# A change to a kernel

A Trainium2 kernel in Tile for eight cores. Each change is traced through the code before it is run; then its result is given, and at the end why.

## The inputs

From the reference program:

~~~python
kernel_name = 'mk_cond_seq_d1_seqx_r4_a1ac83'
~~~

The reference program's inputs, by name, type and shape, before any split over the cores:

~~~text
x: bfloat16 [8, 512, 256]
cond_1024: bfloat16 [8, 256]
L0_cond_ln1_w: bfloat16 [256]
L0_cond_ln1_b: bfloat16 [256]
L0_cond_ln2_w: bfloat16 [256]
L0_cond_ln2_b: bfloat16 [256]
L0_cond_wq: bfloat16 [256, 256]
L0_cond_bq: bfloat16 [256]
L0_cond_wk: bfloat16 [256, 256]
L0_cond_bk: bfloat16 [256]
L0_cond_wv: bfloat16 [256, 256]
L0_cond_bv: bfloat16 [256]
L0_cond_wo: bfloat16 [256, 256]
L0_cond_bo: bfloat16 [256]
L0_cond_wt_attn: bfloat16 [256, 512]
L0_cond_bt_attn: bfloat16 [512]
L0_cond_wt_ffn: bfloat16 [256, 512]
L0_cond_bt_ffn: bfloat16 [512]
L0_cond_w1: bfloat16 [256, 1024]
L0_cond_b1: bfloat16 [1024]
L0_cond_w2: bfloat16 [1024, 256]
L0_cond_b2: bfloat16 [256]
~~~

## The kernel

This version passes the check below.

~~~python
import numpy as np
from contextlib import ExitStack
from concourse import bass, mybir, masks
from concourse.libnrt import PhysicalAddress, logical_to_physical_core_id
from concourse.kernels.custom_comms.operand import get_peer_info
DT = mybir.dt
BF = DT.bfloat16
F32 = DT.float32
AF = mybir.ActivationFunctionType
OP = mybir.AluOpType
AX = mybir.AxisListType
ET = mybir.EngineType
P = "L0_cond_"
EPS = 1e-5
def input_shard_spec():
    return {
        "x": (("core_a", "core_b", "hbm"), None, None),
        "cond_1024": (("core_a", "core_b", "hbm"), None),
    }
def chip_cores(arm):
    base = arm.logical - arm.logical % 8
    return arm.logical % 8, [
        PhysicalAddress.from_phys(logical_to_physical_core_id(base + r, arm.node_id_4), node_id=arm.node_id_4)
        for r in range(8)
    ]
def kernel(tc, ins, outs):
    nc = tc.nc
    out = outs[0]
    W = {k[len(P):]: v for k, v in ins.items() if k.startswith(P)}
    with ExitStack() as es:
        const = es.enter_context(tc.sbuf_pool(name="const", bufs=1))
        work = es.enter_context(tc.sbuf_pool(name="work", bufs=2))
        ppool = es.enter_context(tc.sbuf_pool(name="ppool", bufs=14))
        pS = es.enter_context(tc.psum_pool(name="pS", bufs=2))
        pE = es.enter_context(tc.psum_pool(name="pE", bufs=3))
        pO = es.enter_context(tc.psum_pool(name="pO", bufs=1))
        es.enter_context(tc.manual_schedule())
        every = const.tile([128, 8, 4, 256], BF, name="every")
        def row(ap, n):
            return ap[:].rearrange("(a b) -> a b", b=n)
        def wide(nm, c, d):
            t = const.tile([128, c, d], BF, name="w_" + nm)
            return t, W[nm][:, :].rearrange("(c p) d -> p c d", p=128)
        x = const.tile([128, 4, 256], BF, name="x")
        crows = const.tile([2, 128], BF, name="crows")
        rows = const.tile([8, 128], BF, name="rows")
        rows2 = const.tile([18, 128], BF, name="rows2")
        qkrows = const.tile([8, 128], BF, name="qkrows")
        b1rows = const.tile([8, 128], BF, name="b1rows")
        brow = const.tile([1, 256], BF, name="brow")
        b2b = const.tile([128, 256], BF, name="b2b")
        rowoff = {}
        for base, lst in ((2, (("ln1_w", 2), ("ln1_b", 2), ("bt_attn", 4))),
                          (10, (("ln2_w", 2), ("ln2_b", 2), ("bt_ffn", 4), ("b1", 8), ("bv", 2)))):
            for nm, k in lst:
                rowoff[nm] = (base, k)
                base += k
        def load_row(eng, nm):
            o, k = rowoff[nm]
            t, o = (rows, o - 2) if o < 10 else (rows2, o - 10)
            eng.dma_start(out=t[o:o + k, :], in_=row(W[nm], 128))
        def load_qk(eng, i, nm):
            eng.dma_start(
                out=qkrows[4 * i:4 * i + 4, :].rearrange("g (j e) -> g j e", e=32)[:, :, 1:17],
                in_=W[nm][:].rearrange("(g j e) -> g j e", g=4, e=16))
        wta, wta_d = wide("wt_attn", 2, 512)
        w_q, wq_d = wide("wq", 2, 256)
        w_k, wk_d = wide("wk", 2, 256)
        wv, wv_d = wide("wv", 2, 256)
        wo, wo_d = wide("wo", 2, 256)
        wtf, wtf_d = wide("wt_ffn", 2, 512)
        w1, w1_d = wide("w1", 2, 1024)
        w2, w2_d = wide("w2", 8, 256)
        dummy = const.tile([128, 512], BF, name="dummy")
        nc.vector.memset(dummy[:], 0.0)
        nc.vector.memset(qkrows[:], 0.0)
        epsc = const.tile([128, 1], F32, name="epsc")
        nc.vector.memset(epsc[:], EPS)
        xsrc = ins["x"][0, :, :].rearrange("(p t) d -> p t d", t=4)
        nc.sync.dma_start(out=x[:, 0:2, :], in_=xsrc[:, 0:2, :])
        nc.scalar.dma_start(out=x[:, 2:4, :], in_=xsrc[:, 2:4, :])
        ident = const.tile([128, 128], BF, name="ident")
        masks.make_identity(nc, ident[:])
        nc.gpsimd.dma_start(out=w_k[:], in_=wk_d)
        nc.sync.dma_start(out=crows[:], in_=ins["cond_1024"][0, :].rearrange("(a b) -> a b", b=128))
        nc.scalar.dma_start(out=wta[:], in_=wta_d)
        load_row(nc.sync, "bt_attn")
        load_row(nc.sync, "ln1_w")
        load_row(nc.sync, "ln1_b")
        nc.gpsimd.dma_start(out=w_q[:], in_=wq_d)
        nc.scalar.preload_act_table_set("natural_log_exp_and_others")
        load_qk(nc.gpsimd, 1, "bk")
        load_qk(nc.gpsimd, 0, "bq")
        kadd = const.tile([128, 4], F32, name="kadd")
        nc.gpsimd.memset(kadd[:], 0.0)
        for j in range(4):
            nc.gpsimd.memset(kadd[32 * j:32 * j + 1, :], 1.0)
        wqp = const.tile([128, 2, 16, 32], BF, name="wqp")
        wkp = const.tile([128, 2, 16, 32], BF, name="wkp")
        nc.vector.memset(wkp[:], 0.0)
        nc.vector.memset(wqp[:], 0.0)
        ones = const.tile([1, 128], BF, name="ones")
        nc.vector.memset(ones[:], 1.0)
        for c in range(2):
            nc.gpsimd.tensor_copy(wkp[:, c, :, 1:17], w_k[:, c, :].rearrange("p (h e) -> p h e", e=16))
        for c in range(2):
            nc.gpsimd.tensor_copy(wqp[:, c, :, 1:17], w_q[:, c, :].rearrange("p (h e) -> p h e", e=16))
        nms = []
        for i in range(4):
            t = const.tile([128, 4, 32], BF, name=f"nm{i}")
            nc.gpsimd.memset(t[:], 0.0)
            nms.append(t)
        vaug = const.tile([128, 4, 16, 17], BF, name="vaug")
        nc.gpsimd.memset(vaug[:, :, :, 16:17], 1.0)
        cc = es.enter_context(tc.collective(replica_groups=[list(range(8))], shared_outs=[every[:]], sems=4))
        nc.sync.dma_start(out=wv[:], in_=wv_d)
        for nm in ("bt_ffn", "ln2_w", "ln2_b", "bv", "b1"):
            load_row(nc.sync, nm)
        nc.sync.dma_start(out=wtf[:], in_=wtf_d)
        nc.sync.dma_start(out=wo[:], in_=wo_d)
        nc.sync.dma_start(out=brow[:], in_=row(W["bo"], 256))
        nc.sync.dma_start(out=w1[:], in_=w1_d)
        nc.sync.dma_start(out=w2[:], in_=w2_d)
        nc.sync.dma_start(out=b1rows[:], in_=row(W["b1"], 128))
        nc.sync.dma_start(out=b2b[:], in_=W["b2"][:].partition_broadcast(128))
        vec = const.tile([128, 28], F32, name="vec")
        vecb = const.tile([128, 28], BF, name="vecb")
        qkb = const.tile([128, 8], F32, name="qkb")
        def col(nm):
            o, k = rowoff[nm]
            return vec[:, o:o + k]
        def modvec_pe(wt, nm, ps=None):
            if ps is None:
                ps = pE.tile([128, 4], F32, name="ps_t" + nm, tag="E")
            for j in range(4):
                for c in range(2):
                    nc.tensor.matmul(ps[:, j:j + 1], wt[:, c, j * 128:(j + 1) * 128], vecb[:, c:c + 1], start=(c == 0), stop=(c == 1))
            return ps
        def modvec_dve(ps, btname, wname, bname, nm, between=lambda: None):
            u = const.tile([128, 4], F32, name="u" + nm)
            nc.vector.tensor_add(u[:], ps[:, 0:4], col(btname))
            between()
            A = const.tile([128, 2], F32, name="A" + nm)
            B = const.tile([128, 2], F32, name="B" + nm)
            nc.vector.scalar_tensor_tensor(A[:], u[:, 2:4], 1.0, col(wname), op0=OP.add, op1=OP.mult)
            nc.vector.scalar_tensor_tensor(B[:], u[:, 2:4], 1.0, col(bname), op0=OP.add, op1=OP.mult)
            nc.vector.tensor_add(B[:], B[:], u[:, 0:2])
            return A, B
        OM = pO.tile([128, 512], F32, name="OM")
        def warm_s(n):
            ps = pS.tile([128, 2, 512], F32, name="S", tag="S")
            for _ in range(n):
                nc.tensor.matmul(ps[:, 0, :], dummy[:, 0:128], dummy[:], start=True, stop=True)
        def warm(n):
            for _ in range(n):
                S = pS.tile([128, 2, 512], F32, name="S", tag="S")
                nc.tensor.matmul(S[:, 0, :], dummy[:, 0:128], dummy[:], start=True, stop=True)
        z = const.tile([128, 4, 256], BF, name="z")
        st = const.tile([128, 4, 6], F32, name="st1")
        mv = const.tile([128, 4, 2], F32, name="mv1")
        rs = const.tile([128, 4], F32, name="rs1")
        for t in range(4):
            nc.vector.bn_stats(st[:, t, :], x[:, t, :])
        for t in range(4):
            nc.vector.bn_aggr(mv[:, t, :], st[:, t, :])
        warm(8)
        ps_c = pE.tile([128, 2], BF, name="ps_c", tag="E")
        nc.tensor.transpose(ps_c[:], crows[:, :], ident[0:2, 0:2])
        nc.scalar.copy(vecb[:, 0:2], ps_c[:])
        nc.scalar.activation(rs[:], mv[:, :, 1], AF.Ln, bias=epsc[:, 0:1])
        nc.scalar.activation(rs[:], rs[:], AF.Exp, scale=-0.5)
        ps1 = modvec_pe(wta, "1")
        warm(2)
        ps_r = pE.tile([128, 8], BF, name="ps_r", tag="E")
        nc.tensor.transpose(ps_r[:], rows[:, :], ident[0:8, 0:8])
        def zt(t):
            nc.vector.tensor_scalar(z[:, t, :], x[:, t, :], mv[:, t, 0:1], rs[:, t:t + 1], op0=OP.subtract, op1=OP.mult)
        zt(0)
        zt(1)
        nc.vector.tensor_copy(vec[:, 2:10], ps_r[:])
        zt(2)
        A1, B1 = modvec_dve(ps1, "bt_attn", "ln1_w", "ln1_b", "1", lambda: zt(3))
        ps_q = pS.tile([128, 8], BF, name="ps_q", tag="S")
        nc.tensor.transpose(ps_q[:], qkrows[:, :], ident[0:8, 0:8])
        nc.scalar.copy(qkb[:], ps_q[:])
        xnT = const.tile([128, 2, 512], BF, name="xnT")
        zT = [pE.tile([128, 512], BF, name=f"zT{c}", tag="E") for c in range(2)]
        for t in range(4):
            for c in range(2):
                nc.tensor.transpose(zT[c][:, t * 128:(t + 1) * 128], z[:, t, c * 128:(c + 1) * 128], ident[:])
        nc.vector.tensor_scalar(xnT[:, 0, :], zT[0][:], A1[:, 0:1], B1[:, 0:1], op0=OP.mult, op1=OP.add)
        nc.scalar.activation(xnT[:, 1, :], zT[1][:], AF.Identity, bias=B1[:, 1:2], scale=A1[:, 1:2])
        nc.gpsimd.tensor_add(qkb[:, 4:8], qkb[:, 4:8], kadd[:])
        warm(3)
        qT = [const.tile([128, 512], BF, name=f"qT{i}") for i in range(4)]
        kT = [const.tile([128, 512], BF, name=f"kT{i}") for i in range(4)]
        def proj(which, hg, eng, t0=0, t1=4):
            wp, lst, off = (wqp, qT, 0) if which == "q" else (wkp, kT, 4)
            ts_ = slice(t0 * 128, t1 * 128)
            ps = pE.tile([128, 512], F32, name="ps_qk", tag="E")
            for c in range(2):
                nc.tensor.matmul(ps[:, ts_], wp[:, c, 4 * hg:4 * hg + 4, :].rearrange("p h e -> p (h e)"), xnT[:, c, ts_], start=(c == 0), stop=(c == 1))
            bias = qkb[:, off + hg:off + hg + 1]
            if eng == "a":
                nc.scalar.activation(lst[hg][:, ts_], ps[:, ts_], AF.Identity, bias=bias)
            else:
                nc.vector.tensor_scalar_add(lst[hg][:, ts_], ps[:, ts_], bias)
        def vproj(half):
            ps = pE.tile([128, 2, 256], F32, name="ps_v", tag="E")
            for i in range(2):
                kt = 2 * half + i
                for c in range(2):
                    nc.tensor.matmul(ps[:, i, :], xnT[:, c, kt * 128:(kt + 1) * 128], wv[:, c, :], start=(c == 0), stop=(c == 1))
            nc.scalar.copy(vaug[:, 2 * half:2 * half + 2, :, 0:16], ps[:].rearrange("p k (h e) -> p k h e", e=16))
        proj("q", 0, "v", 0, 1)
        proj("k", 0, "a", 0, 2)
        proj("k", 0, "v", 2, 4)
        proj("q", 1, "v", 0, 1)
        proj("k", 1, "a")
        xb = const.tile([128, 4, 256], F32, name="xb")
        L = {}
        def late1():
            ps = OM[:, 0:9].bitcast(BF)
            nc.tensor.transpose(ps, rows2[:, :], ident[0:18, 0:18])
            nc.scalar.copy(vecb[:, 10:28], ps)
            nc.scalar.copy(vec[:, 10:28], ps)
        def late2():
            modvec_pe(wtf, "2", OM[:, 0:4])
        def late3():
            L["AB2"] = modvec_dve(OM[:, 0:4], "bt_ffn", "ln2_w", "ln2_b", "2")
            L["A2s"] = const.tile([128, 2], F32, name="A2s")
            nc.gpsimd.tensor_scalar_mul(L["A2s"][:], L["AB2"][0][:], 1.0 / 16)
        def late4():
            ps = OM[:, 0:256]
            o = rowoff["bv"][0]
            for c in range(2):
                nc.tensor.matmul(ps, vecb[:, o + c:o + c + 1].to_broadcast([128, 128]), wo[:, c, :], start=(c == 0), stop=False)
            nc.tensor.matmul(ps, ones[:, :], brow[:, :], start=False, stop=True)
            bob = const.tile([128, 256], F32, name="bob")
            nc.scalar.copy(bob[:], ps)
            for t in range(4):
                nc.gpsimd.tensor_add(xb[:, t, :], bob[:], x[:, t, :])
        x1 = const.tile([128, 4, 256], F32, name="x1")
        x1b = const.tile([128, 4, 256], F32, name="x1b")
        x2T = const.tile([128, 2, 512], BF, name="x2T")
        hT = const.tile([128, 8, 512], BF, name="hT")
        y = const.tile([128, 4, 256], BF, name="y")
        O = OM[:, 0:272].rearrange("p (h e) -> p h e", e=17)
        mT = OM[:, 272:400]
        Pb, Q2 = {}, {}
        flip = {}
        def pair(p):
            u = p // 2
            return u // 4, u % 4, 2 * ((p % 2) ^ flip[u])
        def s_pe(p):
            qt, hg, j0 = pair(p)
            S = pS.tile([128, 2, 512], F32, name="S", tag="S")
            for i in range(2):
                r = slice(32 * (j0 + i), 32 * (j0 + i) + 17)
                nc.tensor.matmul(S[:, i, :], qT[hg][r, qt * 128:(qt + 1) * 128], kT[hg][r, :], start=True, stop=True)
            return S
        def s_max(p, S):
            qt, hg, j0 = pair(p)
            nc.vector.tensor_reduce(nms[hg][:, j0:j0 + 2, 0], S[:], axis=AX.X, op=OP.max, negate=True)
        def shift(u):
            qt, hg = u // 4, u % 4
            nc.tensor.matmul(mT, nms[hg][:].rearrange("p j e -> p (j e)"), ident[:], start=True, stop=False)
            nc.tensor.matmul(mT, ident[:], qT[hg][:, qt * 128:(qt + 1) * 128], start=False, stop=True)
            q2 = work.tile([128, 128], BF, name="q2", bufs=4)
            nc.scalar.copy(q2[:], mT)
            Q2[u] = q2
        Et = {}
        def scoresT_pe(p, wide=False):
            qt, hg, j0 = pair(p)
            if wide:
                ps = pS.tile([128, 2, 4, 128], F32, name="Ew", tag="S")
                Et[p] = ps, [ps[:, i] for i in range(2)]
            else:
                Et[p] = None, [pE.tile([128, 4, 128], F32, name="E", tag="E")[:] for i in range(2)]
            for kt in range(4):
                for i in range(2):
                    r = slice(32 * (j0 + i), 32 * (j0 + i) + 17)
                    nc.tensor.matmul(Et[p][1][i][:, kt, :], kT[hg][r, kt * 128:(kt + 1) * 128], Q2[p // 2][r, :], start=True, stop=True)
        def scoresT_act(p):
            j0 = pair(p)[2]
            both, each = Et[p]
            if both is not None:
                Pt = work.tile([128, 2, 4, 128], BF, name="Pw")
                nc.scalar.activation(Pt[:], both[:], AF.Exp, scale=0.25)
                Pb[(p // 2, j0)], Pb[(p // 2, j0 + 1)] = Pt[:, 0], Pt[:, 1]
                return
            for i in range(2):
                Pt = ppool.tile([128, 4, 128], BF, name="Pt")
                nc.scalar.activation(Pt[:], each[i], AF.Exp, scale=0.25)
                Pb[(p // 2, j0 + i)] = Pt[:]
        def scoresT(p):
            scoresT_pe(p)
            scoresT_act(p)
        def av(u, js=range(4)):
            hg = u % 4
            for j in js:
                Pt = Pb[(u, j)]
                h = 4 * hg + j
                for kt in range(4):
                    nc.tensor.matmul(O[:, h, :], Pt[:, kt, :], vaug[:, kt, h, :], start=(kt == 0), stop=(kt == 3))
        on = const.tile([128, 4, 16, 16], BF, name="on")
        oT = const.tile([128, 4, 2, 128], BF, name="oT")
        z2 = const.tile([128, 4, 256], BF, name="z2")
        st2 = const.tile([128, 4, 6], F32, name="st2")
        mv2 = const.tile([128, 4, 2], F32, name="mv2")
        rs2 = const.tile([128, 4], F32, name="rs2")
        hsel = const.tile([8, 8, 128], BF, name="hsel")
        nc.gpsimd.tensor_copy(hsel[:], ident[0:8, 0:8].unsqueeze(2).to_broadcast([8, 8, 128]))
        def norm(t, h0=0, h1=16):
            rec = work.tile([128, h1 - h0], F32, name=f"rec{h1 - h0}")
            nc.vector.reciprocal(rec[:], O[:, h0:h1, 16])
            nc.vector.tensor_mul(on[:, t, h0:h1], O[:, h0:h1, 0:16], rec[:].unsqueeze(2).to_broadcast([128, h1 - h0, 16]))
        def oT_pe(ps, t0, t1):
            for t in range(t0, t1):
                o = on[:, t].rearrange("p h e -> p (h e)")
                for c in range(2):
                    nc.tensor.transpose(ps[:, t - t0, c, :], o[:, c * 128:(c + 1) * 128], ident[:])
        def oT_out(ps, t0, t1, act=False):
            if act:
                nc.scalar.copy(oT[:, t0:t1], ps)
            else:
                nc.vector.tensor_copy(oT[:, t0:t1], ps)
        def wo_pe(ps, t0, t1):
            for t in range(t0, t1):
                for c in range(2):
                    nc.tensor.matmul(ps[:, t - t0, :], oT[:, t, c, :], wo[:, c, :], start=(c == 0), stop=(c == 1))
        def wo_out(ps, t0, t1):
            nc.vector.tensor_add(x1[:, t0:t1, :], ps, xb[:, t0:t1, :])
            for t in range(t0, t1):
                nc.vector.bn_stats(st2[:, t, :], x1[:, t, :])
            for t in range(t0, t1):
                nc.vector.bn_aggr(mv2[:, t, :], st2[:, t, :])
            nc.gpsimd.tensor_add(x1b[:, t0:t1, :], x1[:, t0:t1, :], b2b[:].unsqueeze(1).to_broadcast([128, t1 - t0, 256]))
        def rstd_act(t0, t1):
            nc.scalar.activation(rs2[:, t0:t1], mv2[:, t0:t1, 1], AF.Ln, bias=epsc[:, 0:1])
            nc.scalar.activation(rs2[:, t0:t1], rs2[:, t0:t1], AF.Exp, scale=-0.5)
        def rstd_dve(t):
            I32 = DT.int32
            v = work.tile([128, 1], F32, name="nv")
            g = work.tile([128, 1], F32, name="ng")
            w = work.tile([128, 1], F32, name="nw")
            nc.vector.tensor_scalar_add(v[:], mv2[:, t, 1:2], EPS)
            nc.vector.tensor_scalar(g[:].bitcast(I32), v[:].bitcast(I32), -0.5, float(0x5F3759DF), op0=OP.mult, op1=OP.add)
            for c, o in ((-3.0, g[:]), (-12.0, rs2[:, t:t + 1])):
                nc.vector.scalar_tensor_tensor(w[:], g[:], v[:, 0:1], g[:], op0=OP.mult, op1=OP.mult)
                nc.vector.scalar_tensor_tensor(o, w[:], c, g[:], op0=OP.add, op1=OP.mult)
        def z2_out(t0, t1):
            for t in range(t0, t1):
                nc.vector.tensor_scalar(z2[:, t, :], x1[:, t, :], mv2[:, t, 0:1], rs2[:, t:t + 1], op0=OP.subtract, op1=OP.mult)
        def z2T_pe(ps, t0, t1):
            for c in range(2):
                for t in range(t0, t1):
                    nc.tensor.transpose(ps[:, c, t - t0, :], z2[:, t, c * 128:(c + 1) * 128], ident[:])
        def z2T_out(ps, t0, t1, scaled=False):
            A2, B2 = L["AB2"]
            A2 = L["A2s"] if scaled else A2
            for c in range(2):
                nc.vector.tensor_scalar(x2T[:, c, t0 * 128:t1 * 128], ps[:, c].rearrange("p t q -> p (t q)"),
                                        A2[:, c:c + 1], B2[:, c:c + 1], op0=OP.mult, op1=OP.add)
        def w1_pe(ps, f, t0, t1, start=True, stop=True):
            for c in range(2):
                nc.tensor.matmul(ps, w1[:, c, f * 128:(f + 1) * 128], x2T[:, c, t0 * 128:t1 * 128], start=start and c == 0, stop=stop and c == 1)
        def gelu3(ps, f):
            o = rowoff["b1"][0] + f
            nc.scalar.activation(hT[:, f, 0:384], ps, AF.Gelu, bias=vec[:, o:o + 1])
        def w2_pe(ps, f, t, start, stop):
            nc.tensor.matmul(ps, hT[:, f, t * 128:(t + 1) * 128], w2[:, f, :], start=start, stop=stop)
        outv = out[:, :, :].rearrange("r (p t) d -> p r t d", t=4)
        def ship(i, t0, t1):
            for arm in tc.SwitchCoreId([ET.Pool, ET.SP], n=128):
                rank, pas = chip_cores(arm)
                masks_ = [None] + [get_peer_info(pas[r], pas[0]).peer_dma_mask for r in range(1, 8)]
                far = [r > 0 and bin(masks_[r]).count("1") < 16 for r in range(8)]
                if rank == 0:
                    if i == 0:
                        cc.wait_entry_barrier(synchronizes=[])
                    nc.sync.dma_start(out=outv[:, 0, t0:t1, :], in_=y[:, t0:t1, :])
                    for k in range(2):
                        rs_ = [r for r in range(1, 8) if far[r] == bool(k)]
                        inc = sum(bin(masks_[r]).count("1") for r in rs_)
                        if not rs_:
                            continue
                        runs = [[rs_[0], rs_[0] + 1]]
                        for r in rs_[1:]:
                            if r == runs[-1][1]:
                                runs[-1][1] += 1
                            else:
                                runs.append([r, r + 1])
                        cc.wait_inc(cc.sems[2 * i + k], inc, acquire=[every[:, a:b, t0:t1, :] for a, b in runs])
                        for a, b in runs:
                            nc.sync.dma_start(out=outv[:, a:b, t0:t1, :], in_=every[:, a:b, t0:t1, :])
                else:
                    p = get_peer_info(arm.pa, pas[0])
                    cc.remote_dma(every[:, rank, t0:t1, :], y[:, t0:t1, :], remote_sem=cc.sems[2 * i + far[rank]],
                                  pid=p.peer_pid, routing_id=p.peer_routing_id, dma_engine_mask=p.peer_dma_mask)
        plan = {}
        def at(t, fn, *a):
            plan.setdefault(t, []).append((fn, a))
        NP = 32
        LAG = 4
        at(0, proj, "k", 2, "a")
        at(0, proj, "q", 2, "a", 0, 1)
        at(1, proj, "k", 3, "a")
        at(1, proj, "q", 3, "a", 0, 1)
        at(2, vproj, 0)
        at(2, proj, "q", 0, "a", 1, 4)
        at(3, vproj, 1)
        at(3, proj, "q", 1, "a", 1, 4)
        at(1, late1)
        at(3, late2)
        at(4, late3)
        at(4, proj, "q", 2, "a", 1, 4)
        at(5, late4)
        at(6, proj, "q", 3, "a", 1, 4)
        R = {}
        def sslot(shape, dt, nm):
            return pS.tile(shape, dt, name=nm, tag="S")
        def eslot(shape, dt, nm):
            return pE.tile(shape, dt, name=nm, tag="E")
        def p1(t):
            ps = eslot([128, 1, 2, 128], BF, "oT_ps")
            oT_pe(ps, t, t + 1)
            oT_out(ps[:], t, t + 1, True)
        def p2(t):
            R[t] = eslot([128, 1, 256], F32, "wo_ps")
            wo_pe(R[t], t, t + 1)
        def p3(t):
            wo_out(R[t][:], t, t + 1)
        for u in range(13):
            at(2 * u + 1 + LAG + 2, av, u)
        for t in range(3):
            at(8 * t + 13, norm, t)
            at(8 * t + 15, p1, t)
        for t in range(2):
            at(8 * t + 16, p2, t)
            at(8 * t + 17, p3, t)
            at(8 * t + 19, rstd_act, t, t + 1)
        for t in range(NP):
            if t % 2 == 1 and t >= 3:
                shift(t // 2 - 1)
            if t % 2 == 0:
                flip[t // 2] = 1 - pair(t - LAG)[2] // 2 if t >= LAG else 0
            S = s_pe(t)
            if t >= LAG:
                scoresT(t - LAG)
            s_max(t, S)
            for fn, a in plan.pop(t, []):
                fn(*a)
        assert not plan
        OB = OM[:, 0:128].bitcast(BF).rearrange("p (t c q) -> p t c q", t=1, c=2)
        OW = OM[:, 0:256].rearrange("p (t d) -> p t d", t=1)
        OZ = OM[:, 0:128].bitcast(BF).rearrange("p (c t q) -> p c t q", c=2, t=1)
        hp = {}
        def h_s():
            f = len(hp)
            ps = sslot([128, 2, 512], F32, "h_ps2")
            hp[f], hp[f + 1] = ps[:, 0, 0:384], ps[:, 1, 0:384]
        def w1g(f):
            if f % 2 == 0:
                h_s()
            w1_pe(hp[f], f, 0, 3)
            gelu3(hp[f], f)
        scoresT_pe(28)
        scoresT_pe(29, True)
        scoresT_act(28)
        p2(2)
        shift(15)
        scoresT_act(29)
        z2_out(0, 2)
        p3(2)
        av(13)
        scoresT_pe(30, True)
        scoresT_act(30)
        R["z2"] = eslot([128, 2, 3, 128], BF, "z2_ps")
        z2T_pe(R["z2"], 0, 2)
        scoresT_pe(31)
        rstd_act(2, 3)
        scoresT_act(31)
        z2_out(2, 3)
        z2T_pe(R["z2"][:, :, 2:3], 2, 3)
        z2T_out(R["z2"], 0, 3)
        av(14)
        hq = []
        for g in range(2):
            hq.append(eslot([128, 4, 128], F32, "h_ps"))
            nc.tensor.matmul(hq[g][:], b1rows[:, :], hsel[:, 4 * g:4 * g + 4, :], start=True, stop=False)
        av(15)
        norm(3)
        w1g(0)
        w1g(1)
        oT_pe(OB, 3, 4)
        oT_out(OB, 3, 4)
        w1g(2)
        wo_pe(OW, 3, 4)
        wo_out(OW, 3, 4)
        w1g(3)
        rstd_dve(3)
        z2_out(3, 4)
        yp = eslot([128, 2, 256], F32, "y_ps")
        def w2_01(f):
            for t in range(2):
                w2_pe(yp[:, t, :], f, t, f == 0 and t == 0, f == 7 and t == 1)
        w2_01(0)
        w2_01(1)
        w1g(4)
        w1g(5)
        z2T_pe(OZ, 3, 4)
        z2T_out(OZ, 3, 4, True)
        w2_01(2)
        w2_01(3)
        w1g(6)
        w1g(7)
        w2_01(4)
        w2_01(5)
        for g in range(2):
            for f in range(4):
                w1_pe(hq[g][:, f, :], 4 * g + f, 3, 4, start=False, stop=(f == 3))
            nc.scalar.activation(hT[:, 4 * g:4 * g + 4, 384:512], hq[g][:], AF.Gelu)
            w2_01(6 + g)
        nc.vector.tensor_add(y[:, 0:2, :], yp[:], x1b[:, 0:2, :])
        ship(0, 0, 2)
        for t in (2, 3):
            ps = sslot([128, 256], F32, "y_ps")
            for f in range(8):
                w2_pe(ps[:], f, t, f == 0, f == 7)
            nc.vector.tensor_add(y[:, t, :], ps[:], x1b[:, t, :])
        ship(1, 2, 4)
~~~

## The check

Each version is built for the chip and then run in the instruction-level simulator with its race detector on. The run must end, and the outputs must be finite and agree with the reference within bounds. A version can fail by a data race, a semaphore race, a deadlock, NaN or inf, wrong values, a read of memory that it has not written, or a refusal by the build. The simulator fills memory that was never written with NaN and refuses most reads of bytes that still belong to an earlier tile. Tile gives a tile its slot at its first write; tiles of one tag take their slots in the order in which the code first writes them, while other ready work may be reordered; a deadlock over slots is found when the kernel is built. The race detector takes semaphore waits and drains, with what follows from them, as order. Queue order serves between TensorE's matmuls and transposes, except in the row-tile case below; on another engine it does not order a compute instruction's write after an earlier compute instruction's read, whatever the distance. It also counts as data races, when nothing orders them, two engines on one PSUM bank and 32-partition quadrant, reads included; two matmuls from different row tiles of one tiling mode into one bank and quadrant; and two Pool instructions in which different Q7 cores both read or both write the same 16 partitions, the cores being counted from each operand's start partition. A wait on an engine's compute instruction covers its earlier compute instructions. Most reads of SBUF or PSUM bytes last written under another tensor's name are refused, padding included.

## Change 1, to the kernel above

~~~diff
--- before.py
+++ after.py
@@ -228,8 +228,6 @@
             modvec_pe(wtf, "2", OM[:, 0:4])
         def late3():
             L["AB2"] = modvec_dve(OM[:, 0:4], "bt_ffn", "ln2_w", "ln2_b", "2")
-            L["A2s"] = const.tile([128, 2], F32, name="A2s")
-            nc.gpsimd.tensor_scalar_mul(L["A2s"][:], L["AB2"][0][:], 1.0 / 16)
         def late4():
             ps = OM[:, 0:256]
             o = rowoff["bv"][0]
@@ -339,16 +337,8 @@
         def rstd_act(t0, t1):
             nc.scalar.activation(rs2[:, t0:t1], mv2[:, t0:t1, 1], AF.Ln, bias=epsc[:, 0:1])
             nc.scalar.activation(rs2[:, t0:t1], rs2[:, t0:t1], AF.Exp, scale=-0.5)
-        def rstd_dve(t):
-            I32 = DT.int32
-            v = work.tile([128, 1], F32, name="nv")
-            g = work.tile([128, 1], F32, name="ng")
-            w = work.tile([128, 1], F32, name="nw")
-            nc.vector.tensor_scalar_add(v[:], mv2[:, t, 1:2], EPS)
-            nc.vector.tensor_scalar(g[:].bitcast(I32), v[:].bitcast(I32), -0.5, float(0x5F3759DF), op0=OP.mult, op1=OP.add)
-            for c, o in ((-3.0, g[:]), (-12.0, rs2[:, t:t + 1])):
-                nc.vector.scalar_tensor_tensor(w[:], g[:], v[:, 0:1], g[:], op0=OP.mult, op1=OP.mult)
-                nc.vector.scalar_tensor_tensor(o, w[:], c, g[:], op0=OP.add, op1=OP.mult)
+        def rstd_pool(t0, t1):
+            nc.gpsimd.tensor_scalar(rs2[:, t0:t1], mv2[:, t0:t1, 1], EPS, -0.5, op0=OP.add, op1=OP.pow)
         def z2_out(t0, t1):
             for t in range(t0, t1):
                 nc.vector.tensor_scalar(z2[:, t, :], x1[:, t, :], mv2[:, t, 0:1], rs2[:, t:t + 1], op0=OP.subtract, op1=OP.mult)
@@ -356,9 +346,8 @@
             for c in range(2):
                 for t in range(t0, t1):
                     nc.tensor.transpose(ps[:, c, t - t0, :], z2[:, t, c * 128:(c + 1) * 128], ident[:])
-        def z2T_out(ps, t0, t1, scaled=False):
+        def z2T_out(ps, t0, t1):
             A2, B2 = L["AB2"]
-            A2 = L["A2s"] if scaled else A2
             for c in range(2):
                 nc.vector.tensor_scalar(x2T[:, c, t0 * 128:t1 * 128], ps[:, c].rearrange("p t q -> p (t q)"),
                                         A2[:, c:c + 1], B2[:, c:c + 1], op0=OP.mult, op1=OP.add)
@@ -456,65 +445,63 @@
         OW = OM[:, 0:256].rearrange("p (t d) -> p t d", t=1)
         OZ = OM[:, 0:128].bitcast(BF).rearrange("p (c t q) -> p c t q", c=2, t=1)
         hp = {}
-        def h_s():
-            f = len(hp)
+        def w1_two(f):
             ps = sslot([128, 2, 512], F32, "h_ps2")
-            hp[f], hp[f + 1] = ps[:, 0, 0:384], ps[:, 1, 0:384]
-        def w1g(f):
-            if f % 2 == 0:
-                h_s()
-            w1_pe(hp[f], f, 0, 3)
-            gelu3(hp[f], f)
+            for i in range(2):
+                hp[f + i] = ps[:, i, 0:384]
+                w1_pe(hp[f + i], f + i, 0, 3)
+        def gelu_two(f):
+            for i in range(2):
+                gelu3(hp[f + i], f + i)
         scoresT_pe(28)
         scoresT_pe(29, True)
+        shift(15)
         scoresT_act(28)
         p2(2)
-        shift(15)
         scoresT_act(29)
+        scoresT_pe(30, True)
         z2_out(0, 2)
         p3(2)
-        av(13)
-        scoresT_pe(30, True)
         scoresT_act(30)
         R["z2"] = eslot([128, 2, 3, 128], BF, "z2_ps")
         z2T_pe(R["z2"], 0, 2)
+        av(13)
         scoresT_pe(31)
-        rstd_act(2, 3)
         scoresT_act(31)
+        rstd_pool(2, 3)
         z2_out(2, 3)
         z2T_pe(R["z2"][:, :, 2:3], 2, 3)
         z2T_out(R["z2"], 0, 3)
         av(14)
-        hq = []
-        for g in range(2):
-            hq.append(eslot([128, 4, 128], F32, "h_ps"))
-            nc.tensor.matmul(hq[g][:], b1rows[:, :], hsel[:, 4 * g:4 * g + 4, :], start=True, stop=False)
+        w1_two(0)
         av(15)
         norm(3)
-        w1g(0)
-        w1g(1)
+        gelu_two(0)
+        w1_two(2)
+        gelu_two(2)
+        hq = [eslot([128, 4, 128], F32, "h_ps") for g in range(2)]
         oT_pe(OB, 3, 4)
         oT_out(OB, 3, 4)
-        w1g(2)
+        for g in range(2):
+            nc.tensor.matmul(hq[g][:], b1rows[:, :], hsel[:, 4 * g:4 * g + 4, :], start=True, stop=False)
         wo_pe(OW, 3, 4)
         wo_out(OW, 3, 4)
-        w1g(3)
-        rstd_dve(3)
+        rstd_pool(3, 4)
         z2_out(3, 4)
         yp = eslot([128, 2, 256], F32, "y_ps")
         def w2_01(f):
             for t in range(2):
                 w2_pe(yp[:, t, :], f, t, f == 0 and t == 0, f == 7 and t == 1)
         w2_01(0)
+        w1_two(4)
+        gelu_two(4)
         w2_01(1)
-        w1g(4)
-        w1g(5)
+        w2_01(2)
+        w1_two(6)
+        gelu_two(6)
+        w2_01(3)
         z2T_pe(OZ, 3, 4)
-        z2T_out(OZ, 3, 4, True)
-        w2_01(2)
-        w2_01(3)
-        w1g(6)
-        w1g(7)
+        z2T_out(OZ, 3, 4)
         w2_01(4)
         w2_01(5)
         for g in range(2):
~~~

### Trace

1. The diff, in order.
 - `late3`: drops the `A2s` tile and its Pool multiply by 1/16.
 - `rstd_dve` (integer-seeded Newton, `nv/ng/nw`) is replaced by `rstd_pool`: one Pool `tensor_scalar`, add EPS then pow -0.5, `mv2` to `rs2`.
 - `z2T_out`: loses `scaled`.
 - `h_s`/`w1g` become `w1_two`/`gelu_two`: tag "S", two `h_ps2` halves per call.
 - Tail: `shift(15)` moves before `scoresT_act(28)`; `scoresT_pe(30, True)` before `z2_out(0, 2)`; `av(13)` after the first `z2T_pe`; `rstd_act(2, 3)` becomes `rstd_pool(2, 3)` after `scoresT_act(31)`; `w1_two(0)` moves before `av(15)`; the `hq` bias matmuls move after `oT_out`; the w1/gelu/w2 order changes; the last `z2T_out` is unscaled.

2. Scale of tile 3. What was the 1/16 for? The old seed g went through `(v*g*g - 3)*g`, which is -2·y1, then `(v*4*y1² - 12)*(-2*y1)`, which is 16·y2. So `rs2[:, 3]` held 16/σ and `A2s` undid it. The new line gives (var+EPS)^-0.5 without a factor, and `A2` is used as it stands. Both sides of the factor leave together. No printed line still names `A2s`, `scaled`, `rstd_dve`, `h_s` or `w1g`.

3. Legality of `rstd_pool`. Operands: `mv2[:, 2:3, 1]` is [128,1] fp32 in SBUF, `rs2[:, 2:3]` is [128,1] fp32 in SBUF. The Trainium skill's GPSIMD page bars that engine from PSUM only; neither operand lies there. Whether the pow ALU op is accepted on Pool, the Trainium skill does not say, and no printed line refuses it. The base is var+EPS, positive, so no NaN can arise from a fractional power. All operands start at partition 0, so each Q7 core stays on its own 16 partitions.

4. Ordering of `rs2`. Column 2: `bn_aggr` on DVE writes `mv2[:, 2]` in `p3(2)`; Pool reads it, and `z2_out(2, 3)` on DVE reads the result. `p3(2)` precedes both in the code. Column 3: `wo_out(OW, 3, 4)`, `rstd_pool(3, 4)`, `z2_out(3, 4)`, in that order. Columns 0 and 1 come from `rstd_act` at trips 19 and 27. These are cross-engine reads of tracked tiles, so semaphores follow. The Pool predecessor is the `x1b` add, on other bytes.

5. Tag "S", two slots of two banks each. After the loop S30 and S31 hold them. `scoresT_pe(29, True)` takes S30's slot after `s_max(30)`; `scoresT_pe(30, True)` takes S31's after `s_max(31)`. Both maxima are issued inside the loop. `w1_two(0)` takes Ew29's slot (exp 29 is issued), `w1_two(2)` Ew30's (exp 30 is issued). `w1_two(4)` needs the f=0,1 tile, freed by `gelu_two(0)`; `w1_two(6)` needs the f=2,3 tile, freed by `gelu_two(2)`. The two `y_ps` tiles follow `gelu_two(4)` and `gelu_two(6)`. Each releaser stands earlier in the code, so no circular wait forms.

6. Tag "E", three one-bank slots. End of loop: E27a, E27b, oT_ps(2). Then E28a, E28b and wo_ps(2), after exp 27 twice and the `oT_out` copy. `R["z2"]` takes E28a's after exp 28. E31a takes E28b's. E31b takes wo_ps's, released by `p3(2)`, which is written before `scoresT_pe(31)` and waits on no later PE work. `hq[0]` follows z2's reader `z2T_out`, `hq[1]` exp 31, and `yp` exp 31's second half. Does building both `hq` tiles before `oT_pe` matter? The slot comes at the first write, and the bias matmuls still precede `w2_01(0)`: same order as the handles.

7. `shift(15)` early. It needs `nms[3]` from `s_max(30)` and `s_max(31)`, both issued. It writes `OM[:, 272:400]` after the q2(14) copy. Does its `start=True` hurt O in the same bank? It clears bits over the bank, not data, and each `av` group runs kt 0..3 unbroken on PE, so no group is open. Q2[15] reuses Q2[11]'s buffer, last read by scores 22 and 23. `scoresT_pe(30)` reads Q2[15] after its copy, which ACT now does before exp 28.

8. `av(13)` later. It reads the tiles of p=26,27. Can `ppool` block? Pt31 has tile indices 58,59, reusing slots of u=11, whose `av` ran at trip 29. Pt28 reuses slots of u=10, read by `av(10)` at trip 27. The two `Pw` tiles fit two buffers. O heads 4..7 are written before `norm(3)`; `av(12)` ran at trip 31, after `norm(2)` at trip 29.

9. `w1_two(0)` before `av(15)`. It reads `x2T[:, c, 0:384]`, written by `z2T_out(R["z2"], 0, 3)` above it; that needs z2T for t=0..2, all earlier on PE. `R["z2"][:, :, 2:3]` with `t - t0 = 0` reaches the third block. `av(15)` needs exp 31, ahead of any gelu on ACT. Halves f and f+1 lie in separate banks.

10. `hq` accumulation. The bias matmul has `start=True` over 512 columns, the whole bank; `w1_pe` later adds with `start=False` onto set bits. No other start falls in that bank between. Its K=8 row tile follows z2 or E31a only after a DVE or ACT reader has released the slot, so a wait separates the row tiles.

11. `yp`: f=0,t=0 starts, and t=1 meets clear bits and overwrites. hT reads: f=0 after `gelu_two(0)`; f=2,3 after `gelu_two(2)`; f=4,5 after `gelu_two(4)`; f=6,7 after `gelu_two(6)`. f runs 0,1,2,3,4,5,6,7 once each.

12. OM chain: `norm(3)` reads O, then OB is written, copied, OW written, read by `wo_out`, OZ written, read by `z2T_out`. One tensor, PE against DVE in one bank; Tile serializes such pairs within a tensor. OZ's `x2T[:, :, 384:512]` precedes the `hq` matmuls.

13. Weighing. No fault is found. The riskiest new access is the Pool pow into `rs2`, read by `z2_out`; the tracked read of `rs2[:, t:t + 1]` closes its ordering, and the unscaled `A2` closes its value. What remains open is acceptance of pow on Pool. The version is expected to pass.

Verdict before the run: it passes the check (chance of passing: 84 in 100).

### Result

The version was refused by the build.

~~~text
AssertionError: tensor_scalar on nc.gpsimd: op0=add and op1=pow must each be one of bypass, add, subtract, mult, max, min, is_equal, is_gt, is_ge, is_le, is_lt, the Pool engine's TENSOR_SCALAR op set (neuron-cc: NCC_IXCG966 "Instruction engine check failed (Pool)"; a bit-vector op pair is a Vector-engine-only form there, NCC_IBIR766). not_equal and the bit-vector ops run on nc.vector.tensor_scalar; divide, pow, mod and abs_max on neither engine's tensor_scalar
~~~

## Trying a fix

The build stops at the one line of `rstd_pool`: a `tensor_scalar` on `nc.gpsimd` with `op0=OP.add, op1=OP.pow`. The message lists the Pool engine's TENSOR_SCALAR ops; `add` is among them and `pow` is not, so the pair is refused. Steps 3 and 13 left exactly this open. Moving the line to `nc.vector` is no cure, since the message puts `pow` on neither engine's `tensor_scalar`. Both calls, `rstd_pool(2, 3)` and `rstd_pool(3, 4)`, go through this line. A repair must supply (var+EPS)^-0.5, unscaled because `A2s` is gone, from allowed ops. The removed routine's `add` and int32 seed are taken back on `nc.vector`, where they passed. Two Newton steps g*(1.5 - 0.5*v*g*g) run on Pool as `mult` and `add`, which keeps the change's engine, order and unscaled `A2`.

~~~diff
--- before.py
+++ after.py
@@ -339,5 +339,15 @@
             nc.scalar.activation(rs2[:, t0:t1], rs2[:, t0:t1], AF.Exp, scale=-0.5)
         def rstd_pool(t0, t1):
-            nc.gpsimd.tensor_scalar(rs2[:, t0:t1], mv2[:, t0:t1, 1], EPS, -0.5, op0=OP.add, op1=OP.pow)
+            I32 = DT.int32
+            v = work.tile([128, t1 - t0], F32, name="nv")
+            g = work.tile([128, t1 - t0], F32, name="ng")
+            w = work.tile([128, t1 - t0], F32, name="nw")
+            nc.vector.tensor_scalar_add(v[:], mv2[:, t0:t1, 1], EPS)
+            nc.vector.tensor_scalar(g[:].bitcast(I32), v[:].bitcast(I32), -0.5, float(0x5F3759DF), op0=OP.mult, op1=OP.add)
+            for o in (g[:], rs2[:, t0:t1]):
+                nc.gpsimd.tensor_mul(w[:], g[:], g[:])
+                nc.gpsimd.tensor_mul(w[:], w[:], v[:])
+                nc.gpsimd.tensor_scalar(w[:], w[:], -0.5, 1.5, op0=OP.mult, op1=OP.add)
+                nc.gpsimd.tensor_mul(o, g[:], w[:])
         def z2_out(t0, t1):
             for t in range(t0, t1):
~~~

No `pow` remains, and the Pool `tensor_scalar` uses only `mult` and `add`. The result is 1/σ after two Newton steps, matching the unscaled `A2`. The three small tiles take the room of the removed ones; two buffers serve the two calls. All Pool operands start at partition 0, and the DVE to Pool to DVE chain follows code order, so no cycle forms. The remaining risk is a fault in the reordered tail that the refusal hid. Chance of passing: 86 in 100.

The patched version passed the check.

The run confirms that the build accepts the Newton form and that the outputs stay within bounds; the patched version was not run on a chip. It cures the fault. The try's "keeps the change's engine" holds only in part: the EPS addition and the int32 seed run on `nc.vector`, now for `rstd_pool(2, 3)` as well, so the change's wholly Pool routine is given up. Both calls are mended by the one definition.

## Why change 1 failed

The rule comes from the build's message: both ops of a `tensor_scalar` issued on Pool must belong to that engine's op set for the instruction, and a power belongs to neither engine's. Before the change no line asked for one: `rstd_act` used Ln and Exp on ScalarE for token tiles 0 to 2, and `rstd_dve` used only add and multiply on VectorE for tile 3.

On a chip. The build refuses this version, so no program exists and nothing reaches a chip.

The trace in hindsight. Step 3 went wrong. It asked whether pow is accepted on Pool, answered that "no printed line refuses it", and went on; step 13 named it again as open and still forecast a pass. The absence of a refusal was taken as permission.

The printed code gave warning signs, though not the op list. Apart from DMAs and the helper calls, the passing kernel's printed Pool instructions use only memset, copy, add and multiply, and no line on any engine uses `OP.pow`. It went to the length of an integer-seeded Newton iteration in `rstd_dve` and Ln followed by Exp in `rstd_act` to get a power of -0.5, which is odd if one `tensor_scalar` could do it.

Steps 2, 6 and 11 hold on recount. The patched version leaves the reordered tail as the change wrote it, and it passed, so the refusal hid no second fault there that the check finds.

To carry over. When a change gives a `tensor_scalar` an ALU op that no passing line uses, check that op against the issuing engine's op set for that instruction form; by the message pow is in neither the Pool nor the Vector engine's set, while a power of -0.5 built from a seed on `nc.vector` and Newton steps of multiply and add on Pool was accepted.
